# A change to a kernel

A Trainium2 kernel in Tile for eight cores. Each change is traced through the code before it is run; then its result is given, and at the end why.

## The inputs

From the reference program:

~~~python
kernel_name = 'mk_audio_tower_d1_tok_audfeat512_r4_aff45f'
~~~

The reference program's inputs, by name, type and shape, before any split over the cores:

~~~text
x: bfloat16 [32, 256, 64]
L0_tok_W: bfloat16 [128, 320]
L0_tok_b: bfloat16 [128]
L0_tok_gamma: bfloat16 [128]
L0_tok_beta: bfloat16 [128]
L0_attn_qkv_w: bfloat16 [128, 384]
L0_attn_qkv_b: bfloat16 [384]
L0_attn_rpb: bfloat16 [16, 25]
L0_attn_proj_w: bfloat16 [128, 128]
L0_attn_proj_b: bfloat16 [128]
L0_ffn_Wg: bfloat16 [128, 8]
L0_ffn_bg: bfloat16 [8]
L0_ffn_W1: bfloat16 [8, 128, 512]
L0_ffn_b1: bfloat16 [8, 512]
L0_ffn_W2: bfloat16 [8, 512, 128]
L0_ffn_b2: bfloat16 [8, 128]
~~~

## The kernel

This version passes the check below.

~~~python
from concourse import bass, mybir
from concourse.libnrt import PhysicalAddress, get_dma_mask_from_physical, logical_to_physical_core_id
A = mybir.AluOpType
F = mybir.ActivationFunctionType
X = mybir.AxisListType
BF = mybir.dt.bfloat16
F32 = mybir.dt.float32
GROUPS = [list(range(8))]
SLOT_OF = [0, 1, 3, 2]
ORDER = (0, 2, 1, 3, 4, 6, 5, 7)
def input_shard_spec():
    return {"x": (("core_a", "core_b", "hbm"), None, None)}
def ov(ap, off, dims):
    return bass.AP(ap.tensor, ap.offset + off, [list(ap.ap[0])] + [list(d) for d in dims])
def slot_of(gi):
    return 4 * (gi // 4) + SLOT_OF[gi % 4]
def row(ap):
    return ap.rearrange("(o c) -> o c", o=1)
def kernel(tc, ins, outs):
    nc = tc.nc
    v, s, g, pe = nc.vector, nc.scalar, nc.gpsimd, nc.tensor
    out = outs[0]
    x = ins["x"]
    with tc.sbuf_pool(name="sb", bufs=1) as sb, tc.psum_pool(name="ps", bufs=1) as ps:
        def T(shape, dt=BF, name=None, bufs=1):
            return sb.tile(shape, dt, name=name, tag=name, bufs=bufs)
        def P(name, dt=F32):
            return ps.tile([128, 512] if dt == F32 else [128, 1024], dt, name=name, tag="mm", bufs=4)
        def P2(name):
            return ps.tile([128, 2, 512], F32, name=name, tag="big", bufs=2)
        with tc.manual_schedule():
            xs = T([128, 576], name="xs")
            xall = x[:, :, :].rearrange("b t d -> (b t d)")
            base = bass.AP(xall.tensor, xall.offset, [[512, 127], [1, 576]])
            nc.sync.dma_start(out=xs[0:127, :], in_=base)
            wn = T([128, 320], name="wn")
            nc.scalar.dma_start(out=wn[:], in_=ins["L0_tok_W"][:, :])
            nc.scalar.dma_start(out=xs[127:128, 0:512], in_=row(xall[127 * 512 : 128 * 512]))
            nc.gpsimd.dma_start(out=xs[127:128, 512:576], in_=row(xall[0:64]))
            s.preload_act_table_set("natural_log_exp_and_others")
            prow = T([8, 128], name="prow")
            nc.sync.dma_start(out=prow[0:1, :], in_=row(ins["L0_tok_b"][:]))
            nc.sync.dma_start(out=prow[1:2, :], in_=row(ins["L0_tok_gamma"][:]))
            nc.sync.dma_start(out=prow[2:3, :], in_=row(ins["L0_tok_beta"][:]))
            nc.sync.dma_start(out=prow[3:6, :], in_=ins["L0_attn_qkv_b"][:].rearrange("(a c) -> a c", a=3))
            nc.sync.dma_start(out=prow[6:7, :], in_=row(ins["L0_attn_proj_b"][:]))
            qkvw = T([128, 384], name="qkvw")
            nc.sync.dma_start(out=qkvw[:], in_=ins["L0_attn_qkv_w"][:, :])
            pw = T([128, 128], name="pw")
            nc.sync.dma_start(out=pw[:], in_=ins["L0_attn_proj_w"][:, :])
            wg = T([128, 8], name="wg")
            nc.sync.dma_start(out=wg[:], in_=ins["L0_ffn_Wg"][:, :])
            bg = T([128, 8], name="bg")
            nc.sync.dma_start(out=bg[:], in_=row(ins["L0_ffn_bg"][:]).to_broadcast([128, 8]))
            b1n = T([8, 512], name="b1n")
            nc.sync.dma_start(out=b1n[:], in_=ins["L0_ffn_b1"][:, :])
            b2 = T([1, 8, 128], name="b2")
            nc.sync.dma_start(out=b2[:], in_=ins["L0_ffn_b2"][:, :].rearrange("(o e) h -> o e h", o=1))
            idf = T([128, 128], F32, name="idf")
            g.memset(idf[:], 0.0)
            g.affine_select(out=idf[:], in_=idf[:], pattern=[[-1, 128]], compare_op=A.not_equal, fill=1.0, base=0, channel_multiplier=1)
            rp = T([128, 25], name="rp")
            rsrc = ins["L0_attn_rpb"][:, :]
            g.dma_start(out=rp[:], in_=bass.AP(rsrc.tensor, rsrc.offset, [[0, 8], [25, 16], [1, 25]]))
            eps = T([128, 1], F32, name="eps")
            v.memset(eps[:], 1e-5)
            warm = T([128, 512], name="warm")
            v.memset(warm[:], 0.0)
            mo = T([128, 128], name="mo")
            v.memset(mo[:], 1.0 / 128)
            onesr = T([1, 128], name="onesr")
            v.memset(onesr[:], 1.0)
            idb = T([128, 128], name="idb")
            v.tensor_copy(idb[:], idf[:])
            nidb = T([128, 128], name="nidb")
            v.tensor_scalar(nidb[:], idf[:], -1.0, None, A.mult)
            cen = T([128, 128], F32, name="cen")
            v.tensor_scalar(cen[:], idf[:], -1.0 / 128, None, A.add)
            ncen = T([128, 128], F32, name="ncen")
            v.tensor_scalar(ncen[:], cen[:], -1.0, None, A.mult)
            sel = T([16, 2], F32, name="sel")
            v.tensor_reduce(sel[:], ov(idf[0:16, 0:16], 0, [[1, 2], [2, 8]]), X.X, A.add)
            v.tensor_scalar(sel[:], sel[:], 0.125, None, A.mult)
            hs = T([128, 2, 32], name="hs")
            g.memset(hs[:], 1.0)
            for par in range(2):
                g.affine_select(out=hs[:, par, :], in_=hs[:, par, :], pattern=[[-8, 32]], compare_op=A.is_ge, fill=0.0, base=128 * par, channel_multiplier=1)
                g.affine_select(out=hs[:, par, :], in_=hs[:, par, :], pattern=[[8, 32]], compare_op=A.is_ge, fill=0.0, base=7 - 128 * par, channel_multiplier=-1)
            yf = T([128, 2, 512], F32, name="yf")
            yb = T([128, 2, 512], name="yb")
            pv = [T([128, 13, 512], name=f"pv{h}") for h in range(2)]
            gath = [T([126, 8, 256], F32, name=f"gath{h}") for h in range(2)]
            rb = T([128, 14, 63], name="rb")
            g.memset(rb[:, 13, :], -30000.0)
            g.tensor_copy(rb[:, 0:13, :], ov(rp[:], 6, [[1, 13], [0, 63]]))
            for lo in (0, 64):
                for l in range(6):
                    g.tensor_copy(rb[lo : lo + 16, 0:13, l], rp[lo : lo + 16, 12 - l : 25 - l])
            for lo in (32, 96):
                for l in range(57, 63):
                    g.tensor_copy(rb[lo : lo + 16, 0:13, l], rp[lo : lo + 16, 62 - l : 75 - l])
            wp = ps.tile([128, 512], F32, name="wp", tag="big", bufs=2)
            for _ in range(6):
                pe.matmul(wp[:], warm[:, 0:128], warm[:], start=True, stop=True)
            tw = P("tw", BF)
            for k in range(3):
                n = 128 if k < 2 else 64
                pe.transpose(tw[0:n, 128 * k : 128 * k + 128], wn[:, 128 * k : 128 * k + n], idb[:])
            wT = T([128, 3, 128], name="wT")
            cols = T([128, 8], F32, name="cols")
            x2 = [T([128, 512], name=f"x2{h}") for h in range(2)]
            txs = []
            for h in range(2):
                tx8 = P(f"tx8{h}", BF)
                for j in range(8):
                    pe.transpose(tx8[:, 64 * j : 64 * j + 64], xs[64 * h : 64 * h + 64, 64 * j : 64 * j + 128], idb[64 * h : 64 * h + 64, 64 * h : 64 * h + 64])
                txs.append(tx8[:, 0:512].rearrange("p (a c) -> p c a", a=8))
            pt = P("pt", BF)
            pe.transpose(pt[:, 0:7], prow[0:7, :], idb[0:7, 0:7])
            for _ in range(2):
                pe.matmul(wp[:], warm[:, 0:128], warm[:], start=True, stop=True)
            v.tensor_copy(wT[:, 0:2, :], tw[:, 0:256].rearrange("p (a c) -> p a c", a=2))
            v.tensor_copy(wT[0:64, 2, :], tw[0:64, 256:384])
            v.tensor_copy(x2[0][:].rearrange("p (c a) -> p c a", a=8), txs[0])
            s.copy(x2[1][:].rearrange("p (c a) -> p c a", a=8), txs[1])
            v.tensor_copy(cols[:, 0:7], pt[:, 0:7])
            bst = T([128, 4, 6], F32, name="bst")
            for b in range(4):
                cp = P("cp")
                for k in range(3):
                    n = 128 if k < 2 else 64
                    o = 256 * (b % 2) + 2 * k
                    pe.matmul(cp[:, 0:252], wT[0:n, k, :], x2[b // 2][0:n, o : o + 252], start=(k == 0), stop=(k == 2))
                yo = 252 * (b % 2)
                s.activation(yf[:, b // 2, yo : yo + 252], cp[:, 0:252], F.Relu, bias=cols[:, 0:1])
                v.bn_stats(bst[:, b, :], yf[:, b // 2, yo : yo + 252])
            for h in range(2):
                g.tensor_copy(yb[:, h, 0:504], yf[:, h, 0:504])
            Ss = {}
            def bias(hf):
                S = Ss[hf] = P2("S")
                for a in range(2):
                    pe.matmul(S[:, a, 0:441], idb[:], rb[:, 7 * a : 7 * a + 7, :].rearrange("p j l -> p (j l)"), start=True, stop=False, skip_group_check=True)
            bias(0)
            bias(1)
            sm = T([128, 2], F32, name="sm")
            hs4 = T([128, 2, 4, 32], name="hs4")
            g.tensor_copy(hs4[:], ov(hs[:], 0, [[32, 2], [0, 4], [1, 32]]))
            wgf = T([128, 8], F32, name="wgf")
            g.tensor_copy(wgf[:], wg[:])
            dg = T([128, 136], F32, name="dg")
            g.tensor_copy(dg[:, 0:128], idf[:])
            pwg = T([128, 136], name="pwg")
            g.tensor_copy(pwg[:, 0:128], pw[:])
            bqs = T([128, 1], F32, name="bqs")
            sc = 8.0 ** -0.5
            g.tensor_scalar(bqs[:], cols[:, 3:4], sc, None, A.mult)
            v.bn_aggr(sm[:], bst[:])
            v.scalar_tensor_tensor(sm[:, 1:2], sm[:, 0:1], sm[:, 0:1], sm[:, 1:2], A.mult, A.add)
            tps = P("tps")
            pe.transpose(tps[0:2, 0:128], sm[:], idf[:])
            mine = T([2, 128], F32, name="mine")
            v.tensor_copy(mine[:], tps[0:2, 0:128])
            every = T([16, 128], F32, name="every")
            with tc.collective(replica_groups=GROUPS, shared_outs=[every[:]], sems=1) as cc:
                inc = cc.remote_dma_broadcast_einops(every[:], mine[:], remote_sem=cc.sems[0], repeat="R p c -> S (R p) c")
                cc.wait_inc(cc.sems[0], inc, acquire=[every[:]])
            w1 = T([128, 8, 512], name="w1")
            g.dma_start(out=w1[:], in_=ins["L0_ffn_W1"][:, :, :].rearrange("e h i -> h e i"))
            w2 = T([128, 8, 4, 128], name="w2")
            g.dma_start(out=w2[:], in_=ins["L0_ffn_W2"][:, :, :].rearrange("e (i c) h -> i e c h", c=4))
            es = T([128, 2, 128], name="es")
            te = P("te", BF)
            for par in range(2):
                pe.transpose(te[:, 128 * par : 128 * par + 128], hs4[:, par, :, :].rearrange("p r c -> p (r c)"), idb[:])
            pe.transpose(te[:, 256:384], pw[:], idb[:])
            for c in range(4):
                pe.transpose(te[:, 512 + 8 * c : 520 + 8 * c], b1n[:].rearrange("e (i c) -> e c i", c=4)[:, c, :], idb[0:8, 0:8])
            b1 = T([128, 4, 8], F32, name="b1")
            pwTf = T([128, 128], F32, name="pwTf")
            s.copy(pwTf[:], te[:, 256:384])
            s.copy(es[:], te[:, 0:256].rearrange("p (a c) -> p a c", a=2))
            s.copy(b1[:].rearrange("p c e -> p (c e)"), te[:, 512:544])
            gp = P("gp")
            pe.matmul(gp[:, 0:8], cen[:], wgf[:], start=True, stop=True)
            s.copy(dg[:, 128:136], gp[:, 0:8])
            gp2 = P("gp2")
            pe.matmul(gp2[:, 0:8], pwTf[:], dg[:, 128:136], start=True, stop=True)
            s.copy(pwg[:, 128:136], gp2[:, 0:8])
            stp = P("stp")
            pe.matmul(stp[:, 0:2], every[:], sel[:], start=True, stop=True)
            st = T([128, 2], F32, name="st")
            v.tensor_copy(st[:], stp[:, 0:2])
            nv = T([128, 1], F32, name="nv")
            v.scalar_tensor_tensor(nv[:], st[:, 0:1], st[:, 0:1], st[:, 1:2], A.mult, A.subtract)
            s.activation(nv[:], nv[:], F.Ln, scale=-1.0, bias=eps[:])
            s.activation(nv[:], nv[:], F.Exp, scale=-0.5)
            acen = T([128, 128], name="acen")
            v.tensor_scalar(acen[:], cen[:], nv[:], cols[:, 1:2], A.mult, A.mult)
            ca = T([128, 1], F32, name="ca")
            v.tensor_tensor(ca[:], nv[:], cols[:, 1:2], A.mult)
            ncc = T([128, 1], F32, name="ncc")
            v.scalar_tensor_tensor(ncc[:], ca[:], st[:, 0:1], cols[:, 2:3], A.mult, A.subtract)
            ccen = T([128, 1], F32, name="ccen")
            dga = T([128, 136], F32, name="dga")
            cpbb = T([128, 128], F32, name="cpbb")
            cbt = T([128, 136], F32, name="cbt")
            npc = T([128, 1], F32, name="npc")
            g.tensor_tensor(npc[:], cols[:, 6:7], ncc[:], A.subtract)
            g.tensor_copy(cpbb[:], npc[:].to_broadcast([128, 128]))
            g.tensor_scalar(dga[:], dg[:], ca[:], None, A.mult)
            def centre():
                ccp = P("ccp")
                pe.matmul(ccp[:, 0:1], ncen[:], ncc[:], start=True, stop=True)
                v.tensor_copy(ccen[:], ccp[:, 0:1])
            def token_const():
                cbp = P("cbp")
                pe.matmul(cbp[:, 0:136], cpbb[:], dg[:], start=True, stop=True)
                v.tensor_copy(cbt[:], cbp[:, 0:136])
            qkvs, prs, ps_, pns, pxs, h1s, xts, cbs = {}, {}, {}, {}, {}, {}, {}, {}
            xns, hps, rstds, qks, mxs = {}, {}, {}, {}, {}
            for h in range(2):
                qkvs[h] = T([128, 3, 504], name=f"qkv{h}")
                xns[h] = T([128, 504], name=f"xn{h}")
                prs[h] = T([128, 13, 504], name=f"pr{h}")
                pxs[h] = T([128, 13, 504], name=f"px{h}")
            def ln_h(hf, b):
                o = 252 * b
                hp = hps[hf, b] = P("hp")
                pe.matmul(hp[:, 0:252], acen[:], yb[:, hf, o : o + 252], start=True, stop=True)
            def ln_a(hf, b):
                hp = hps[hf, b]
                sq = T([128, 252], name="sq", bufs=2)
                s.activation(sq[:], hp[:, 0:252], F.Square, bias=ccen[:])
                pe.matmul(hp[:, 256:508], mo[:], sq[:], start=True, stop=True, skip_group_check=True)
            def ln_b(hf, b):
                hp = hps[hf, b]
                rstd = rstds[hf, b] = T([128, 252], F32, name="rstd", bufs=2)
                s.activation(rstd[:], hp[:, 256:508], F.Ln, bias=eps[:])
                s.activation(rstd[:], rstd[:], F.Exp, scale=-0.5)
            def ln_c(hf, b):
                o = 252 * b
                xn = xns[hf]
                v.scalar_tensor_tensor(xn[:, o : o + 252], hps[hf, b][:, 0:252], ccen[:], rstds[hf, b][:], A.add, A.mult)
                for i in range(2):
                    qk = qks[hf, b, i] = P("qk")
                    pe.matmul(qk[:, 0:252], qkvw[:, 128 * i : 128 * i + 128], xn[:, o : o + 252], start=True, stop=True)
                s.activation(qkvs[hf][:, 0, o : o + 252], qks[hf, b, 0][:, 0:252], F.Identity, bias=bqs[:], scale=sc)
            def ln_d(hf, b):
                o = 252 * b
                v.tensor_scalar(qkvs[hf][:, 1, o : o + 252], qks[hf, b, 1][:, 0:252], cols[:, 4:5], None, A.add)
            def val(hf):
                vv = P("vv")
                pe.matmul(vv[:, 0:504], qkvw[:, 256:384], xns[hf][:], start=True, stop=True)
                s.activation(qkvs[hf][:, 2, :], vv[:, 0:504], F.Identity, bias=cols[:, 5:6])
            def product(hf, b, a):
                pr, q0, k0, o = prs[hf], qkvs[hf][:, 0, :], qkvs[hf][:, 1, :], 252 * b
                nj, j0 = 7 - a, 7 * a
                g.tensor_tensor(ov(pr[:], 504 * j0 + o, [[504, nj], [246, 2], [1, 6]]), ov(q0, o, [[0, nj], [246, 2], [1, 6]]), ov(k0, o + j0, [[1, nj], [239, 2], [0, 6]]), A.mult)
                v.tensor_tensor(ov(pr[:], 504 * j0 + o + 6, [[504, nj], [1, 240]]), ov(q0, o + 6, [[0, nj], [1, 240]]), ov(k0, o + j0, [[1, nj], [1, 240]]), A.mult)
            def score(hf, b, a):
                S, pr, nj = Ss[hf], prs[hf], 7 - a
                for gi in (0, 2, 1, 3):
                    gi = gi + 4 * b
                    slot = slot_of(gi)
                    pb = 32 * (slot // 2)
                    pe.matmul(S[pb : pb + 32, a, 0 : 63 * nj].rearrange("p (j l) -> p j l", j=nj), hs[:, slot % 2, :], pr[:, 7 * a : 7 * a + nj, 63 * gi : 63 * gi + 63], start=False, stop=False, skip_group_check=True)
            def soft_a(hf):
                S = Ss[hf]
                mx = T([128, 63], name="mx", bufs=2)
                v.tensor_reduce(mx[:], S[:, :, 0:441].rearrange("p a (j l) -> p l a j", j=7), X.XY, A.max)
                mxs[hf] = mx
            def soft_m(hf):
                S, mx = Ss[hf], mxs[hf]
                for a in range(2):
                    pe.matmul(S[:, a, 0:441].rearrange("p (j l) -> p j l", j=7), nidb[:], ov(mx[:], 0, [[0, 7], [1, 63]]), start=False, stop=True, skip_group_check=True)
            def soft_e(hf):
                p_ = ps_[hf] = T([128, 2, 441], name="p_", bufs=2)
                s.activation(p_[:], Ss[hf][:, :, 0:441], F.Exp)
            def soft_s(hf):
                pf = ps_[hf][:].rearrange("p a c -> p (a c)")
                smp = P("smp")
                for j in range(13):
                    pe.matmul(smp[:, 0:63], idb[:], pf[:, 63 * j : 63 * j + 63], start=(j == 0), stop=(j == 12))
                ps_[hf, 1] = smp
            def soft_c(hf):
                pf = ps_[hf][:].rearrange("p a c -> p (a c)")
                rs = T([128, 63], name="rs", bufs=2)
                with nc.allow_low_precision("softmax weights are bf16"):
                    v.reciprocal(rs[:], ps_[hf, 1][:, 0:63])
                pn = pns[hf] = T([128, 13, 63], name="pn", bufs=2)
                v.tensor_tensor(pn[:], pf[:, 0:819].rearrange("p (j l) -> p j l", j=13), ov(rs[:], 0, [[0, 13], [1, 63]]), A.mult)
            def expand(hf, a, part):
                pn, px, nj = pns[hf], pxs[hf], 7 - a
                for slot in ORDER[4 * part : 4 * part + 4]:
                    gi = [k for k in range(8) if slot_of(k) == slot][0]
                    pb = 32 * (slot // 2)
                    ex = P("ex")
                    pe.matmul(ex[:, 0 : 63 * nj], es[pb : pb + 32, slot % 2, :], pn[pb : pb + 32, 7 * a : 7 * a + nj, :].rearrange("p j l -> p (j l)"), start=True, stop=True, tile_position=(pb, 0))
                    s.copy(px[:, 7 * a : 7 * a + nj, 63 * gi : 63 * gi + 63], ex[:, 0 : 63 * nj].rearrange("p (j l) -> p j l", j=nj))
            def weigh(hf, a, bs=(0, 1)):
                px, v0, nj, j0 = pxs[hf], qkvs[hf][:, 2, :], 7 - a, 7 * a
                for b in bs:
                    o = 252 * b
                    g.tensor_tensor(ov(pv[hf][:], 512 * j0 + o, [[512, nj], [246, 2], [1, 6]]), ov(px[:], 504 * j0 + o, [[504, nj], [246, 2], [1, 6]]), ov(v0, o + j0, [[1, nj], [239, 2], [0, 6]]), A.mult)
                    v.tensor_tensor(ov(pv[hf][:], 512 * j0 + o + 6, [[512, nj], [1, 240]]), ov(px[:], 504 * j0 + o + 6, [[504, nj], [1, 240]]), ov(v0, o + j0, [[1, nj], [1, 240]]), A.mult)
            tks, lns = {}, {}
            def project(hf, a):
                if a == 0:
                    tk4 = tks[hf] = P2("tk")
                    tk = tk4[:].rearrange("p a (b c) -> p (a b) c", b=2)
                    for blk in range(4):
                        pe.matmul(tk[0:126, blk, 0:136], yf[:, hf, blk : blk + 501 : 4], dga[:], start=(blk % 2 == 0), stop=False, skip_group_check=True)
                tk = tks[hf][:].rearrange("p a (b c) -> p (a b) c", b=2)
                for blk in range(4):
                    for j in range(7 * a, 13 if a else 7):
                        pe.matmul(tk[0:126, blk, 0:136], pv[hf][:, j, blk : blk + 501 : 4], pwg[:], start=False, stop=(j == 12), skip_group_check=True)
            def norm2_a(hf):
                tk = tks[hf][:].rearrange("p a (b c) -> p (a b) c", b=2)
                h1 = h1s[hf] = T([126, 4, 136], F32, name=f"h1{hf}")
                st2 = T([126, 4, 6], F32, name=f"st2{hf}")
                mv2 = T([126, 4, 2], F32, name=f"mv2{hf}")
                for blk in range(4):
                    v.tensor_tensor(h1[:, blk, :], tk[0:126, blk, 0:136], cbt[0:126, :], A.add)
                for blk in range(4):
                    v.bn_stats(st2[:, blk, :], h1[:, blk, 0:128])
                for blk in range(4):
                    v.bn_aggr(mv2[:, blk, :], st2[:, blk, :])
                rs2 = T([126, 4], F32, name=f"rs2{hf}")
                s.activation(rs2[:], mv2[:, :, 1], F.Ln, bias=eps[0:126, :])
                s.activation(rs2[:], rs2[:], F.Exp, scale=-0.5)
                lns[hf] = (mv2, rs2)
            def norm2_b(hf):
                h1 = h1s[hf]
                mv2, rs2 = lns[hf]
                x2n = T([126, 4, 128], name=f"x2n{hf}")
                for blk in range(4):
                    v.tensor_scalar(x2n[:, blk, :], h1[:, blk, 0:128], mv2[:, blk, 0:1], rs2[:, blk : blk + 1], A.subtract, A.mult)
                tx = P("tx", BF)
                for blk in range(4):
                    pe.transpose(tx[:, 126 * blk : 126 * blk + 126], x2n[:, blk, :], idb[0:126, 0:126])
                xt = xts[hf] = T([128, 504], name=f"xt{hf}")
                v.tensor_copy(xt[:], tx[:, 0:504])
            def route(hf):
                h1 = h1s[hf]
                mv2, rs2 = lns[hf]
                lg = T([126, 4, 8], F32, name=f"lg{hf}")
                v.tensor_tensor(lg[:], h1[:, :, 128:136], ov(rs2[:], 0, [[1, 4], [0, 8]]), A.mult)
                v.tensor_tensor(lg[:], lg[:], ov(bg[0:126, :], 0, [[0, 4], [1, 8]]), A.add)
                m1 = T([126, 4], F32, name=f"m1{hf}")
                v.tensor_reduce(m1[:], lg[:], X.X, A.max)
                v.tensor_tensor(lg[:], lg[:], ov(m1[:], 0, [[1, 4], [0, 8]]), A.subtract)
                ee = T([126, 4, 8], F32, name=f"ee{hf}")
                s.activation(ee[:], lg[:], F.Exp)
                l2 = T([126, 4, 8], F32, name=f"l2{hf}")
                v.tensor_scalar(l2[:], lg[:], 0.0, -1e30, A.is_ge, A.mult)
                v.tensor_tensor(l2[:], l2[:], lg[:], A.add)
                m2 = T([126, 4], F32, name=f"m2{hf}")
                v.tensor_reduce(m2[:], l2[:], X.X, A.max)
                se = T([126, 4], F32, name=f"se{hf}")
                v.tensor_reduce(se[:], ee[:], X.X, A.add)
                v.reciprocal(se[:], se[:])
                cb = cbs[hf] = T([126, 4, 8], F32, name=f"cb{hf}")
                v.tensor_tensor(cb[:], lg[:], ov(m2[:], 0, [[1, 4], [0, 8]]), A.is_ge)
                v.tensor_tensor(cb[:], cb[:], ee[:], A.mult)
                v.tensor_tensor(cb[:], cb[:], ov(se[:], 0, [[1, 4], [0, 8]]), A.mult)
            hts = {}
            def up(hf, e):
                ht = hts[hf, e] = T([128, 4, 504], name="ht", bufs=3)
                for c in range(4):
                    fp = P("fp")
                    lhs = w1[:, e, :].rearrange("p (i c) -> p c i", c=4)[:, c, :]
                    pe.matmul(fp[:, 0:504], lhs, xts[hf][:], start=True, stop=True)
                    s.activation(ht[:, c, :], fp[:, 0:504], F.Gelu_apprx_tanh, bias=b1[:, c, e : e + 1])
            og = [T([126, 4, 128], name=f"og{h}") for h in range(2)]
            def down(hf, e):
                ht, cb = hts[hf, e], cbs[hf]
                y2 = P2("y2")
                yp = y2[0:126, 0, :].rearrange("p (a c) -> p a c", a=4)
                for blk in range(4):
                    pe.matmul(yp[:, blk, :], onesr[:, 0:126], b2[:, e, :], start=(blk == 0), stop=False, skip_group_check=True)
                for c in range(4):
                    for blk in range(4):
                        pe.matmul(yp[:, blk, :], ht[:, c, 126 * blk : 126 * blk + 126], w2[:, e, c, :], start=False, stop=(c == 3), skip_group_check=True)
                for blk in range(4):
                    src = h1s[hf][:, blk, 0:128] if e == 0 else accs[hf][:, blk, :]
                    dst = og[hf][:, blk, :] if e == 7 else accs[hf][:, blk, :]
                    v.scalar_tensor_tensor(dst, yp[:, blk, :], cb[:, blk, e : e + 1], src, A.mult, A.add)
            accs = [T([126, 4, 128], F32, name=f"acc{h}") for h in range(2)]
            def ship(cc, hf):
                for arm in tc.SwitchCoreId([mybir.EngineType.Pool], n=512):
                    rank = arm.logical % 8
                    lg0 = (arm.logical - rank) % 128
                    def phys(lg):
                        return logical_to_physical_core_id(lg, arm.node_id_4, trn_type="TRN2")
                    me, root = phys(lg0 + rank), phys(lg0)
                    assert me == arm.pa.phys
                    pa = PhysicalAddress.from_phys(root)
                    cc.remote_dma(
                        gath[hf][:, rank, :].bitcast(BF),
                        og[hf][:].rearrange("p a c -> p (a c)"),
                        remote_sem=cc.sems[hf],
                        pid=pa.pnc,
                        routing_id=pa.rid,
                        dma_engine_mask=get_dma_mask_from_physical(me, root),
                    )
                    if rank == 0:
                        total = sum(bin(get_dma_mask_from_physical(phys(lg0 + r), root)).count("1") for r in range(8))
                        cc.wait_inc(cc.sems[hf], total, acquire=[gath[hf][:]])
            def store(hf):
                of = out[:, :, :].rearrange("b t c -> (b t c)").rearrange("(r h p f) -> h p r f", r=8, h=2, p=126)
                gv = gath[hf][:].bitcast(BF)
                nc.sync.dma_start(out=of[hf, :, 0:4, :], in_=gv[:, 0:4, :])
                nc.sync.dma_start(out=of[hf, :, 4:8, :], in_=gv[:, 4:8, :])
            ln_h(0, 0)
            ln_h(0, 1)
            centre()
            ln_a(0, 0)
            ln_a(0, 1)
            ln_b(0, 0)
            ln_b(0, 1)
            ln_c(0, 0)
            ln_c(0, 1)
            ln_d(0, 0)
            product(0, 0, 0)
            product(0, 0, 1)
            ln_d(0, 1)
            val(0)
            ln_h(1, 0)
            ln_h(1, 1)
            ln_a(1, 0)
            ln_a(1, 1)
            ln_b(1, 0)
            ln_b(1, 1)
            score(0, 0, 0)
            score(0, 0, 1)
            product(0, 1, 0)
            score(0, 1, 0)
            product(0, 1, 1)
            score(0, 1, 1)
            soft_a(0)
            soft_m(0)
            soft_e(0)
            ln_c(1, 0)
            ln_c(1, 1)
            ln_d(1, 0)
            ln_d(1, 1)
            soft_s(0)
            product(1, 0, 0)
            soft_c(0)
            expand(0, 0, 0)
            val(1)
            product(1, 0, 1)
            product(1, 1, 0)
            expand(0, 0, 1)
            score(1, 0, 0)
            score(1, 0, 1)
            weigh(0, 0, (0,))
            product(1, 1, 1)
            expand(0, 1, 0)
            score(1, 1, 0)
            score(1, 1, 1)
            token_const()
            weigh(0, 0, (1,))
            soft_a(1)
            expand(0, 1, 1)
            soft_m(1)
            soft_e(1)
            project(0, 0)
            weigh(0, 1, (0,))
            soft_s(1)
            weigh(0, 1, (1,))
            soft_c(1)
            expand(1, 0, 0)
            project(0, 1)
            expand(1, 0, 1)
            norm2_a(0)
            weigh(1, 0, (0,))
            norm2_b(0)
            expand(1, 1, 0)
            route(0)
            weigh(1, 0, (1,))
            up(0, 0)
            expand(1, 1, 1)
            weigh(1, 1, (0,))
            project(1, 0)
            up(0, 1)
            weigh(1, 1, (1,))
            project(1, 1)
            norm2_a(1)
            norm2_b(1)
            route(1)
            for h in range(2):
                g.memset(gath[h][:], 0.0)
            seq = [(h, e) for h in range(2) for e in range(8)]
            with tc.collective(replica_groups=GROUPS, shared_outs=[gath[0][:], gath[1][:]], sems=2) as cc:
                for i, (h, e) in enumerate(seq):
                    if 0 < i < 15:
                        up(*seq[i + 1])
                    down(h, e)
                    if e == 7:
                        ship(cc, h)
                        store(h)
~~~

## The check

Each version is built for the chip and then run in the instruction-level simulator with its race detector on. The run must end, and the outputs must be finite and agree with the reference within bounds. A version can fail by a data race, a semaphore race, a deadlock, NaN or inf, wrong values, a read of memory that it has not written, or a refusal by the build. The simulator fills memory that was never written with NaN and refuses most reads of bytes that still belong to an earlier tile. Tile gives a tile its slot at its first write; tiles of one tag take their slots in the order in which the code first writes them, while other ready work may be reordered; a deadlock over slots is found when the kernel is built.

## Change 1, to the kernel above

~~~diff
--- before.py
+++ after.py
@@ -54,8 +54,8 @@
             nc.sync.dma_start(out=bg[:], in_=row(ins["L0_ffn_bg"][:]).to_broadcast([128, 8]))
             b1n = T([8, 512], name="b1n")
             nc.sync.dma_start(out=b1n[:], in_=ins["L0_ffn_b1"][:, :])
-            b2 = T([1, 8, 128], name="b2")
-            nc.sync.dma_start(out=b2[:], in_=ins["L0_ffn_b2"][:, :].rearrange("(o e) h -> o e h", o=1))
+            b2 = T([8, 128], name="b2")
+            nc.sync.dma_start(out=b2[:], in_=ins["L0_ffn_b2"][:, :])
             idf = T([128, 128], F32, name="idf")
             g.memset(idf[:], 0.0)
             g.affine_select(out=idf[:], in_=idf[:], pattern=[[-1, 128]], compare_op=A.not_equal, fill=1.0, base=0, channel_multiplier=1)
@@ -68,8 +68,6 @@
             v.memset(warm[:], 0.0)
             mo = T([128, 128], name="mo")
             v.memset(mo[:], 1.0 / 128)
-            onesr = T([1, 128], name="onesr")
-            v.memset(onesr[:], 1.0)
             idb = T([128, 128], name="idb")
             v.tensor_copy(idb[:], idf[:])
             nidb = T([128, 128], name="nidb")
@@ -305,14 +303,15 @@
                     g.tensor_tensor(ov(pv[hf][:], 512 * j0 + o, [[512, nj], [246, 2], [1, 6]]), ov(px[:], 504 * j0 + o, [[504, nj], [246, 2], [1, 6]]), ov(v0, o + j0, [[1, nj], [239, 2], [0, 6]]), A.mult)
                     v.tensor_tensor(ov(pv[hf][:], 512 * j0 + o + 6, [[512, nj], [1, 240]]), ov(px[:], 504 * j0 + o + 6, [[504, nj], [1, 240]]), ov(v0, o + j0, [[1, nj], [1, 240]]), A.mult)
             tks, lns = {}, {}
-            def project(hf, a):
-                if a == 0:
-                    tk4 = tks[hf] = P2("tk")
-                    tk = tk4[:].rearrange("p a (b c) -> p (a b) c", b=2)
-                    for blk in range(4):
-                        pe.matmul(tk[0:126, blk, 0:136], yf[:, hf, blk : blk + 501 : 4], dga[:], start=(blk % 2 == 0), stop=False, skip_group_check=True)
+            accs = [T([126, 4, 128], F32, name=f"acc{h}") for h in range(2)]
+            def residual(hf):
+                tk4 = tks[hf] = P2("tk")
+                tk = tk4[:].rearrange("p a (b c) -> p (a b) c", b=2)
+                for blk in range(4):
+                    pe.matmul(tk[0:126, blk, 0:136], yf[:, hf, blk : blk + 501 : 4], dga[:], start=(blk % 2 == 0), stop=False, skip_group_check=True)
+            def project(hf, a, blks):
                 tk = tks[hf][:].rearrange("p a (b c) -> p (a b) c", b=2)
-                for blk in range(4):
+                for blk in blks:
                     for j in range(7 * a, 13 if a else 7):
                         pe.matmul(tk[0:126, blk, 0:136], pv[hf][:, j, blk : blk + 501 : 4], pwg[:], start=False, stop=(j == 12), skip_group_check=True)
             def norm2_a(hf):
@@ -364,29 +363,39 @@
                 v.tensor_tensor(cb[:], lg[:], ov(m2[:], 0, [[1, 4], [0, 8]]), A.is_ge)
                 v.tensor_tensor(cb[:], cb[:], ee[:], A.mult)
                 v.tensor_tensor(cb[:], cb[:], ov(se[:], 0, [[1, 4], [0, 8]]), A.mult)
+            def bias2(hf):
+                cb = cbs[hf]
+                ct = P("ct")
+                for blk in range(4):
+                    pe.transpose(ct[0:8, 126 * blk : 126 * blk + 126], cb[:, blk, :], idf[0:126, 0:126])
+                cbT = T([8, 504], name=f"cbT{hf}")
+                v.tensor_copy(cbT[:], ct[0:8, 0:504])
+                yb2 = P("yb2")
+                for blk in range(4):
+                    pe.matmul(yb2[0:126, 128 * blk : 128 * blk + 128], cbT[:, 126 * blk : 126 * blk + 126], b2[:], start=(blk == 0), stop=True, skip_group_check=True)
+                v.tensor_tensor(accs[hf][:], yb2[0:126, :].rearrange("p (a c) -> p a c", a=4), h1s[hf][:, :, 0:128], A.add)
             hts = {}
-            def up(hf, e):
-                ht = hts[hf, e] = T([128, 4, 504], name="ht", bufs=3)
-                for c in range(4):
-                    fp = P("fp")
-                    lhs = w1[:, e, :].rearrange("p (i c) -> p c i", c=4)[:, c, :]
-                    pe.matmul(fp[:, 0:504], lhs, xts[hf][:], start=True, stop=True)
-                    s.activation(ht[:, c, :], fp[:, 0:504], F.Gelu_apprx_tanh, bias=b1[:, c, e : e + 1])
+            ys = {}
+            def up(hf, e, c):
+                if c == 0:
+                    hts[hf, e] = T([128, 4, 504], name="ht", bufs=3)
+                ht = hts[hf, e]
+                fp = P("fp")
+                lhs = w1[:, e, :].rearrange("p (i c) -> p c i", c=4)[:, c, :]
+                pe.matmul(fp[:, 0:504], lhs, xts[hf][:], start=True, stop=True)
+                s.activation(ht[:, c, :], fp[:, 0:504], F.Gelu_apprx_tanh, bias=b1[:, c, e : e + 1])
             og = [T([126, 4, 128], name=f"og{h}") for h in range(2)]
-            def down(hf, e):
-                ht, cb = hts[hf, e], cbs[hf]
-                y2 = P2("y2")
-                yp = y2[0:126, 0, :].rearrange("p (a c) -> p a c", a=4)
-                for blk in range(4):
-                    pe.matmul(yp[:, blk, :], onesr[:, 0:126], b2[:, e, :], start=(blk == 0), stop=False, skip_group_check=True)
-                for c in range(4):
+            def down(hf, e, c):
+                ht, cb, acc = hts[hf, e], cbs[hf], accs[hf]
+                if c == 0:
+                    ys[hf, e] = P2("y2")
+                yp = ys[hf, e][0:126, 0, :].rearrange("p (a c) -> p a c", a=4)
+                for blk in range(4):
+                    pe.matmul(yp[:, blk, :], ht[:, c, 126 * blk : 126 * blk + 126], w2[:, e, c, :], start=(c == 0 and blk == 0), stop=(c == 3), skip_group_check=True)
+                if c == 3:
                     for blk in range(4):
-                        pe.matmul(yp[:, blk, :], ht[:, c, 126 * blk : 126 * blk + 126], w2[:, e, c, :], start=False, stop=(c == 3), skip_group_check=True)
-                for blk in range(4):
-                    src = h1s[hf][:, blk, 0:128] if e == 0 else accs[hf][:, blk, :]
-                    dst = og[hf][:, blk, :] if e == 7 else accs[hf][:, blk, :]
-                    v.scalar_tensor_tensor(dst, yp[:, blk, :], cb[:, blk, e : e + 1], src, A.mult, A.add)
-            accs = [T([126, 4, 128], F32, name=f"acc{h}") for h in range(2)]
+                        dst = og[hf][:, blk, :] if e == 7 else acc[:, blk, :]
+                        v.scalar_tensor_tensor(dst, yp[:, blk, :], cb[:, blk, e : e + 1], acc[:, blk, :], A.mult, A.add)
             def ship(cc, hf):
                 for arm in tc.SwitchCoreId([mybir.EngineType.Pool], n=512):
                     rank = arm.logical % 8
@@ -466,38 +475,50 @@
             expand(0, 1, 1)
             soft_m(1)
             soft_e(1)
-            project(0, 0)
+            residual(0)
             weigh(0, 1, (0,))
             soft_s(1)
+            project(0, 0, (0, 1))
+            soft_c(1)
             weigh(0, 1, (1,))
-            soft_c(1)
             expand(1, 0, 0)
-            project(0, 1)
+            project(0, 0, (2, 3))
+            project(0, 1, (0, 1))
             expand(1, 0, 1)
+            project(0, 1, (2, 3))
+            weigh(1, 0, (0,))
             norm2_a(0)
-            weigh(1, 0, (0,))
+            expand(1, 1, 0)
             norm2_b(0)
-            expand(1, 1, 0)
+            residual(1)
+            project(1, 0, (0, 1, 2, 3))
             route(0)
             weigh(1, 0, (1,))
-            up(0, 0)
             expand(1, 1, 1)
+            for c in range(4):
+                up(0, 0, c)
             weigh(1, 1, (0,))
-            project(1, 0)
-            up(0, 1)
             weigh(1, 1, (1,))
-            project(1, 1)
+            bias2(0)
+            project(1, 1, (0, 1, 2, 3))
             norm2_a(1)
+            for c in range(4):
+                up(0, 1, c)
+                down(0, 0, c)
             norm2_b(1)
             route(1)
             for h in range(2):
                 g.memset(gath[h][:], 0.0)
+            bias2(1)
             seq = [(h, e) for h in range(2) for e in range(8)]
             with tc.collective(replica_groups=GROUPS, shared_outs=[gath[0][:], gath[1][:]], sems=2) as cc:
                 for i, (h, e) in enumerate(seq):
-                    if 0 < i < 15:
-                        up(*seq[i + 1])
-                    down(h, e)
+                    if i == 0:
+                        continue
+                    for c in range(4):
+                        if i < 15:
+                            up(*seq[i + 1], c)
+                        down(h, e, c)
                     if e == 7:
                         ship(cc, h)
                         store(h)
~~~

### Trace

1. The hunks in order.
 - `b2` goes from `[1, 8, 128]` on partition 0 to `[8, 128]`, with a plain DMA.
 - `onesr` and its memset are removed.
 - `project` is split into `residual(hf)` (allocates `tk`, tag "big", bufs=2) and `project(hf, a, blks)`. `accs` is created earlier.
 - `bias2(hf)` is new: `ct` and `yb2` (tag "mm", bufs=4), `cbT0`/`cbT1`, and a write of `accs[hf]`.
 - `up` and `down` take one `c` per call. `y2` (tag "big") is kept in `ys`, and `down` loses its bias matmuls.
 - The call list is reordered around `project`, `weigh`, `residual`, `soft_c` and `norm2_a`.
 - The final loop skips i = 0 and interleaves `up` and `down` by c.

2. `b2` and `onesr`. The only reader of `onesr` was the bias matmul in the old `down`, which is gone. The new `b2` has experts on partitions 0..7, and `bias2` uses it as `b2[:]`, with K = 8. The DMA writes all of it. This closes.

3. `bias2`, operand by operand.
 - The four transposes take `cb[:, blk, :]`, fp32 [126, 8], with the identity `idf[0:126, 0:126]`, fp32, into `ct[0:8, 126*blk ...]`. The last ends at column 504, inside one 512-column bank.
 - `cbT` [8, 504] receives `ct[0:8, 0:504]`, all of it written.
 - The matmuls use lhsT [8, 126] and rhs [8, 128], both bf16, and write `yb2[0:126, 128*blk : 128*blk+128]`, so columns 0..511 are covered.
 - Is `start=(blk == 0)` enough? The Trainium skill's PSUM page says that a first matmul clears the bits of the whole bank over the quadrants it writes, and that a later matmul overwrites where the bit is clear. All four write 126 partitions, hence four quadrants, in disjoint columns. This holds.
 - The final add has one PSUM input and one SBUF input, which is legal for VectorE.
 - `cbs[0]` comes from `route(0)` and `h1s[0]` from `norm2_a(0)`, both emitted before `bias2(0)`. `route(1)` likewise precedes `bias2(1)`.

4. `down` by c. At c=0, blk=0 the start flag clears bank 0 of `y2`; blk 1..3 overwrite their columns; c = 1..3 add. The `fp` matmuls in between sit in "mm" banks, so they clear nothing here. At c=3 the four vector ops read `acc`, which `bias2` has filled before `down(0,0,3)` and before `down(1,0,3)`. For e=7 the destination is `og`. The algebra matches: the sum over experts of weight times b2 is added once, with h1. This closes.

5. Final loop. i=0 is skipped because `down(0,0,c)` was emitted with `up(0,1,c)` after `norm2_a(1)`. At i=1, `up(0,2,c)` precedes `down(0,1,c)`. At i=7, `up(1,0,c)` runs and `xts[1]` exists from `norm2_b(1)`. At i=15 there is no `up`. Each `ht` is written one expert ahead, so two are live against bufs=3. Every expert occurs once in each half.

6. "big" slots, as a deadlock question. First-write order is `wp`, `S(0)`, `S(1)`, `tk(0)`, `tk(1)`, `y2`.... `tk(0)` needs `S(0)` finished: its last reader is `soft_e(0)`, long before. `tk(1)` at `residual(1)` needs the slot of `S(1)`, whose last reader `soft_e(1)` comes earlier. `y2(0,0)` needs `tk(0)` read by `norm2_a(0)`, which is earlier; `y2(0,1)` needs `norm2_a(1)`, also earlier. No cycle. The "mm" tiles of `bias2` and `up` are each consumed by instructions emitted next to them; `smp` of half 1 is read by `soft_c(1)` before the later expansions.

7. Half 0 of the projection. `project(0, 0, (0, 1))` follows `weigh(0, 0, (0,))` and `weigh(0, 0, (1,))`, so all 504 columns of `pv[0]` planes 0..6 are written. `project(0, 1, (0, 1))` and `(2, 3)` follow both `weigh(0, 1, ...)` calls. `residual(0)` precedes all of them. j=12 carries the stop. This closes.

8. Half 1 of the projection. The new list is `weigh(1, 0, (0,))`, `norm2_a(0)`, `expand(1, 1, 0)`, `norm2_b(0)`, `residual(1)`, `project(1, 0, (0, 1, 2, 3))`, `route(0)`, `weigh(1, 0, (1,))`. Has every byte that `project(1, 0, ...)` reads been written by then?
 - `weigh` with b=0 has o=0. The GpSimd op writes columns 0..5 and 246..251, the VectorE op 6..245: columns 0..251 of planes 0..6.
 - With b=1, o=252, it writes columns 252..503.
 - `project` reads `pv[hf][:, j, blk : blk + 501 : 4]`. For blk=0 that is 0, 4, ..., 500: 126 columns, of which 252, 256, ..., 500 (63 columns) belong to b=1. For blk=3 it is 3, ..., 503, again half of them in b=1.
 - `blks` splits by column residue modulo 4, not by halves of the token range, so no choice of blk avoids b=1's columns.

9. Does anything else write them earlier? `pv1` is a separate tile by name, bufs=1, with no memset; `weigh` is its only writer. In the old list `project(1, 0)` came after `weigh(1, 0, (1,))`; now it comes before. Tile's dependencies follow the code's order, so the later write is made to wait on the read, not the reverse. There is no race and no cycle: the matmul reads columns 252..503 of planes 0..6 before any write.

10. Consequence. The lhsT columns 252..503 map to output partitions 63..125 of every blk, so those rows of `tk(1)` take the NaN fill, and `h1`, routing and output half 1 would follow. The read itself is the first event.

11. Weighing. `bias2`, the chunked experts and the slots all hold. The read in step 8 happens on every schedule, because program order fixes it. The forecast is a read of never-written memory by `project(1, 0, ...)`, with NaN as its downstream trace if the read is not itself reported.

Verdict before the run: it reads memory that it has not written, or goes out of bounds (chance of passing: 3 in 100).

### Result

The version read memory that it had not written, or went out of bounds.

~~~text
concourse.bass_interp.WorkerFailure: Worker process crashed during simulation: 1 (exit code 1), 2 (exit code 1), 3 (exit code 1), 4 (exit code 1), 5 (exit code 1), 6 (exit code 1), 7 (exit code 1), 8 (exit code 1)
Worker 1 raised RuntimeError: Attempt to read data for sbuf tensor pv1_160 (id: 29) accessed memory that's partially uninitialized
(The other workers' errors are in this exception's `raised`, and on stderr.)
~~~

## Trying a fix

Step 8 found this fault. The message's tensor `pv1_160` (id 29) is `pv[1]`; its missing bytes are columns 252..503 of planes 0..6, read by `project(1, 0, (0, 1, 2, 3))` before `weigh(1, 0, (1,))`. All eight workers crashed; only worker 1's error is printed. The projection must follow that call.

~~~diff
--- before.py
+++ after.py
@@ -492,7 +492,7 @@
             norm2_b(0)
             residual(1)
-            project(1, 0, (0, 1, 2, 3))
             route(0)
             weigh(1, 0, (1,))
+            project(1, 0, (0, 1, 2, 3))
             expand(1, 1, 1)
             for c in range(4):
~~~

With both b calls of `weigh(1, 0, ...)` ahead, all 504 columns of planes 0..6 are written before the read, and planes 7..12 already precede `project(1, 1, ...)`. No tile is added; `residual(1)` keeps the order of the "big" slots, and `project` allocates nothing. What remains is a hidden fault in `bias2` or the chunked experts, or the bf16 rounding of `cbT` against the bounds, which should be small. Chance of passing: 92 in 100.

The patched version passed the check.

The pass confirms that `pv[1]` was read too early and that the rest of the change holds in the simulator. The patch cures the fault: each column of planes 0..6 is written before `project(1, 0, ...)` reads it. It gives up only the place ahead of `route(0)` and `weigh(1, 0, (1,))`; `residual(1)` stays early. Half 0 already had both writes first, so no other place needs mending. The patched version was not run on a chip.

## Why change 1 failed

Dependencies follow the code's order: a write placed after a read waits for that read and cannot supply it. The check's own statement adds that never-written memory is NaN. Before the change, `project(1, 0)` stood below both `b` calls of `weigh(1, 0, ...)`, and that order alone protected the strided read.

A chip would be harmed: the matmul would take whatever bytes lay in that SBUF, so output partitions 63..125 of every blk could be wrong for half 1 (not run).

The trace in hindsight. The forecast was right. Steps 8 and 9 decided it, and both hold: the strided slice needs both halves of the token range, and the call list put the b=1 `weigh` after the read.

The result settles what step 11 left open, whether the read itself is reported before any NaN: the message is the read. The patched version, which keeps `bias2`, the `c` chunks and the skip of i = 0, passed, which agrees with steps 2 to 6 for the simulator only.

To carry over. When a reordering moves a reader between two partial writers of one tile, list the columns each writer fills and compare them with the reader's strided slice; every partial write whose columns the slice touches and whose values the read needs must come before the read.
